# A change to a kernel

A Trainium2 kernel in raw Bass. Each change is traced through the code before it is run; then its result is given, and at the end why.

## The inputs

From the reference program:

~~~python
kernel_name = 'mk_conv_attn_hybrid_d4_conv_nchw512_r4_acbb0f'
~~~

The reference program's inputs, by name, type and shape:

~~~text
x: float32 [16, 128, 16, 16]
L0_conv_conv_w: float32 [32, 128, 1, 1]
L0_conv_conv_b: float32 [32]
L0_conv_conv_k_w: float32 [1, 2, 1, 1]
L0_conv_conv_k_b: float32 [1]
L0_conv_conv_k2_w: float32 [1, 2, 1, 1]
L0_conv_conv_k2_b: float32 [1]
L0_conv_conv_kernel_w: float32 [25, 1, 1, 1]
L0_conv_conv_kernel_b: float32 [25]
L0_conv_conv_kernel2_w: float32 [9, 1, 1, 1]
L0_conv_conv_kernel2_b: float32 [9]
L0_conv_adap_bias: float32 [32]
L0_conv_atrous_bias: float32 [32]
L0_conv_fuse_w: float32 [128, 64, 1, 1]
L0_conv_fuse_b: float32 [128]
L2_attn_Wq: float32 [128, 128]
L2_attn_bq: float32 [128]
L2_attn_Wk: float32 [128, 128]
L2_attn_bk: float32 [128]
L2_attn_Wv: float32 [128, 128]
L2_attn_bv: float32 [128]
L2_attn_Wo: float32 [128, 128]
L2_attn_bo: float32 [128]
L2_ffn_router_w: float32 [8, 128]
L2_ffn_w_gate: float32 [8, 128, 256]
L2_ffn_w_up: float32 [8, 128, 256]
L2_ffn_w_down: float32 [8, 256, 128]
L3_attn_Wq: float32 [128, 128]
L3_attn_Wkv: float32 [256, 128]
L3_ffn_Wg: float32 [128, 8]
L3_ffn_W: float32 [8, 128, 512]
L3_ffn_V: float32 [8, 128, 512]
L3_ffn_W2: float32 [8, 512, 128]
~~~

## The kernel

This version passes the check below. Parts that the changes do not touch are left out, as marked.

~~~python
from contextlib import ExitStack
import concourse.bass as bass
from concourse import mybir
F32 = mybir.dt.float32
F32R = mybir.dt.float32r
U32 = mybir.dt.uint32
I32 = mybir.dt.int32
ALU = mybir.AluOpType
ACT = mybir.ActivationFunctionType
AX_X = mybir.AxisListType.X
P = 128
N, C, H, W = 16, 128, 16, 16
PIX = H * W
TOK = N * PIX
TILES = TOK // P
GN_GROUP = C // 32
CM = 32
QUADS = P // CM
KS = 5
TAP_TILES = 9
# ... lines 21 to 25 left out
    def __init__(self, eng, sem, base=0):
        self.eng, self.sem, self.n = eng, sem, base
# ... lines 28 to 31 left out
class Kit:
    used = []
    def __init__(self, nc, ctx):
        self.nc, self.ctx = nc, ctx
    def sb(self, name, shape, dt=F32):
        return self.ctx.enter_context(self.nc.sbuf_tensor(name, shape, dt))
    def sem(self, name):
        s = self.ctx.enter_context(self.nc.semaphore(name))
        Kit.used.append(s)
        return s
class Step:
    def __init__(self, i, c, width):
        self.i, self.c, self.width = i, c, width
    def __add__(self, d):
        return Step(self.i, self.c + d, self.width)
    @property
    def n(self):
        return self.width * self.i + self.c
    @property
    def round(self):
        return self.i + self.c // self.width
    @property
    def b(self):
        return self.c % 2
    @property
    def b4(self):
        return self.c % 4
# ... lines 59 to 68 stand in the diff
            if item is None or 0 <= item < items:
# ... lines 70 to 78 stand in the diff
    numbers = sorted(s.num for s in Kit.used)
# ... lines 80 to 88 left out
def variances(nc, step, stats, tmp, out, count):
    step(nc.vector.tensor_tensor(tmp, stats[:, :, 1], stats[:, :, 4], ALU.subtract))
# ... lines 91 to 97 stand in the diff
    with ExitStack() as ctx:
        k = Kit(nc, ctx)
        xn = top.T[:].rearrange("p t c -> p (t c)")
        cw = k.sb("cw", [P, P])
        cb = k.sb("cb", [P, 1])
        fuse = k.sb("fuse", [P, P])
        ab = k.sb("ab", [2 * CM, 1])
        fb = k.sb("fb", [P, 1])
        taps = k.sb("taps", [P, 4, TAP_TILES])
        scal = k.sb("scal", [P, 6])
        gavg = top.gavg
        stats = k.sb("stats", [P, N, 6])
# ... lines 110 to 117 left out
        counts = k.sb("counts", [P, 2, TAP_TILES])
# ... lines 119 to 124 stand in the diff
        x_in = [k.sem(f"x_in{i}") for i in range(4)]
        w_in, taps_in = k.sem("w_in"), k.sem("taps_in")
        pool_chain, dve_chain = k.sem("pool_chain_a"), k.sem("dve_chain_a")
        consts_ready, pads_ready, own_ready = k.sem("consts_ready"), k.sem("pads_ready"), k.sem("own_rd")
        mean_ready, mean_ps, var_ready, var_ps = (k.sem(s) for s in ("mean_rd", "mean_ps", "var_rd", "var_ps"))
        std_ready, xn_ready = k.sem("std_ready"), k.sem("xn_ready")
        pooled_ready, g_ps, g_ready, bias_ps = (k.sem(s) for s in ("pooled_rd", "g_ps", "g_rd", "bias_ps"))
        feat_ps, feat_act, shift_ready, gk_ready = (k.sem(s) for s in ("feat_ps", "feat_act", "shift_rd", "gk_rd"))
        w_ready, conv_ps, y_ready, out_ps, out_read = (
            k.sem(s) for s in ("w_rd", "conv_ps", "y_rd", "out_ps", "out_read"))
# ... lines 135 to 140 stand in the diff
        block = ctx.enter_context(nc.Block(no_gpsimd_drain=True))
        @block.sync
        def _(sp):
            for i in range(4):
                sp.dma_start(X[:, i * (TOK // 4):(i + 1) * (TOK // 4)],
                             x_dram[:, i * (TOK // 4):(i + 1) * (TOK // 4)]).then_inc(x_in[i], 16)
            for dst, src in ((cw, cw_dram), (cb, cb_dram), (fuse, fuse_dram), (ab, ab_dram), (fb, fb_dram)):
# ... lines 148 to 153 stand in the diff
            step(nc.gpsimd.memset(top.ident[:], 1.0))
            step(nc.gpsimd.affine_select(out=top.ident[:], in_=top.ident[:], compare_op=ALU.is_equal, fill=0.0,
# ... lines 156 to 159 left out
                                         pattern=[[-GN_GROUP, P // GN_GROUP], [0, GN_GROUP]], channel_multiplier=1))
# ... lines 161 to 166 stand in the diff
            act.wait_ge(std_ready, 1)
            nc.scalar.activation(top.rstd[:], VAR, ACT.Sqrt, bias=top.eps5[:]).then_inc(std_ready, 1)
            act.wait_ge(shift_ready, 1)
# ... lines 170 to 196 left out
        def _(pe):
# ... lines 198 to 233 left out
            def fused(pair):
# ... lines 235 to 244 stand in the diff
            for pair in range(PAIRS):
                if pair + 1 < PAIRS:
                    features(pair + 1)
# ... lines 248 to 253 stand in the diff
            step = Chain(dve, dve_chain)
            nc.vector.memset(top.eps5[:], GN_EPS).then_inc(std_ready, 1)
# ... lines 256 to 323 left out
            def outputs(pair):
# ... lines 325 to 328 left out
                last.then_inc(out_read, 1)
                dve.wait_ge(out_read, pair + 1)
                for n in (2 * pair, 2 * pair + 1):
# ... lines 332 to 337 stand in the diff
# ... lines 338 to 340 left out
    X, T, ps = top.X, top.T, top.ps
# ... lines 342 to 353 left out
        mean_ready, mean_ps, var_ready, var_ps, std_ready, norm_ready = (
            k.sem(s) for s in ("b_mean_rd", "b_mean_ps", "b_var_rd", "b_var_ps", "b_std_rd", "b_norm_rd"))
        pad_ready, rows_half, rows_ready, mid_ready, tok_ps, tok_ready = (
            k.sem(s) for s in ("pad_rd", "rows_half", "rows_rd", "mid_rd", "tok_ps", "tok_rd"))
        MEAN, VAR = ps[:, 4, 0:N], ps[:, 4, N:2 * N]
        image = lambda n: X[:, bass.ds(n * PIX, PIX)]
        block = ctx.enter_context(nc.Block(no_gpsimd_drain=True))
# ... lines 361 to 396 left out
            def transpose(at, first, last):
                pe.wait_ge(mid_ready, at.n + 1)
                pe.wait_ge(tok_ready, at.n + 1)
                for half in range(2):
                    o = ps[:, at.b4, half * P:(half + 1) * P]
                    row = half * P
                    nc.tensor.matmul(o, rows[:, at.b4, row:row + P], top.ident[:], start=True, stop=False)
                    nc.tensor.matmul(o, rows[:, at.b4, row + 2 * W:row + 2 * W + P], top.ident[:], start=False,
                                     stop=False)
                    ins = nc.tensor.matmul(o, mid[:, at.b4, row:row + P], top.ident[:], start=False, stop=True)
                ins.then_inc(tok_ps, 1)
# ... lines 408 to 436 left out
def keep_warm(nc, top, products, bank, rhs=None):
# ... lines 438 to 440 left out
def prepare_norm(nc, top, block, k, tag):
    chain, var_ready, std_ready, norm_ready = (
        k.sem(f"{tag}_{s}") for s in ("ln_chain", "ln_var_rd", "ln_std_rd", "ln_rd"))
    tmp = k.sb(f"{tag}_ln_tmp", [P, TILES])
# ... lines 445 to 457 stand in the diff
    eng.sem_inc(passed, 1)
def image_loop(eng, body):
# ... lines 460 to 464 left out
class AttentionWeights:
# ... lines 466 to 473 stand in the diff
        self.bo = k.sb("bo", [P, 2, P])
        self.loaded = k.sem("attention_weights_in")
# ... lines 476 to 482 stand in the diff
def softmax_attention(nc, top, weights):
    T, ps, ident = top.T, top.ps, top.ident
    NH, HD = 8, 16
    HG = 4
    SCALE = HD ** -0.5
    ROW_MAX = HD
    with ExitStack() as ctx:
        k = Kit(nc, ctx)
        wq, wk, wv, wo = weights.wq, weights.wk, weights.wv, weights.wo
        bq, bk, bv, bo = weights.bq, weights.bk, weights.bv, weights.bo
# ... lines 493 to 497 left out
        xn = k.sb("xn_c", [P, 2, 2, C])
        xT = k.sb("xT_c", [P, 2, PIX])
# ... lines 500 to 509 left out
        prob = k.sb("prob", [P, NH, 2, PIX])
        heads_T = k.sb("heads_T", [P, 2, PIX])
# ... lines 512 to 519 stand in the diff
            k.sem(f"c_{s}") for s in ("q_rd", "k_rd", "q_low_rd", "qa_rd", "ka_rd", "kl_rd", "kb_rd", "v_rd"))
        max_ps, max_ready, maxT_ps, qb_ready, score_ps, prob_ready = (
            k.sem(f"c_{s}") for s in ("max_ps", "max_rd", "maxT_ps", "qb_rd", "score_ps", "prob_rd"))
        pv_ps, headsT_ready, heads_ps, inv_ready, heads_ready, att_ps, att_ready, out_ps, bo_added, tok_ready = (
            k.sem(f"c_{s}") for s in ("pv_ps", "headsT_rd", "heads_ps", "inv_rd", "heads_rd", "att_ps", "att_rd",
                                      "out_ps", "bo_added", "tok_rd"))
        Q = ps[:, 4, :].rearrange("p (g t) -> p g t", g=2)
        MAXT = Q
# ... lines 528 to 537 stand in the diff
# ... lines 538 to 544 left out
        def image_exists(known, ahead):
            return known is None or 0 <= known + ahead < N
        def images_up_to(n, known):
# ... lines 548 to 553 stand in the diff
            pool.wait_ge(masks_ready, 1)
# ... lines 555 to 584 left out
        def _(act):
# ... lines 586 to 603 left out
            def values(m, b, first=False):
                act.wait_ge(v_ps, m + 1)
# ... lines 606 to 612 stand in the diff
                    act.wait_ge(pv_ps, 2 * n - 1 + h // HG)
                nc.scalar.activation(prob[:, h].rearrange("p t q -> p (t q)"), ps[:, h % 2, :], ACT.Exp,
                                     scale=SCALE).then_inc(prob_ready, 1)
# ... lines 616 to 653 left out
        def _(pe):
            pe.wait_ge(w_in, 9 * 16)
            def transpose(m, b, first=False):
                pe.wait_ge(xn_ready, m + 1)
                if not first:
                    pe.wait_ge(v_ready, m)
                for t in range(2):
                    last = nc.tensor.transpose(XT[:, t * P:(t + 1) * P], xn[:, b, t, :], ident[:])
                last.then_inc(xT_ps, 1)
# ... lines 663 to 671 left out
            def project_k(m, b, first=False):
                if not first:
                    pe.wait_ge(k_ready, m)
                for g in range(2):
                    last = nc.tensor.matmul(K[:, g], wk[:, g, :], xT[:, b, :], start=True, stop=True)
                last.then_inc(k_ps, 1)
# ... lines 678 to 684 stand in the diff
# ... lines 685 to 746 left out
# ... lines 747 to 753 stand in the diff
                await_max_banks(m, h, True)
                for t in range(2):
# ... lines 756 to 761 stand in the diff
# ... lines 762 to 811 left out
        def _(dve):
# ... lines 813 to 842 left out
            def normalise(n):
# ... lines 844 to 847 left out
                nc.vector.tensor_tensor(heads[:].rearrange("p t (h d) -> p (t h) d", d=HD), h[:, :, 1:1 + HD],
                                        inv[:].unsqueeze(2).broadcast_to([P, 2 * NH, HD]),
                                        ALU.mult).then_inc(heads_ready, 1)
# ... lines 851 to 858 stand in the diff
            normed(0, 0, True)
# ... lines 860 to 899 left out
        last = nc.vector.bn_stats(top.ln_stats[:, bass.ds(t, 1), :].rearrange("p a s -> p (a s)"),
                                  top.T[:, bass.ds(t, 1), :].rearrange("p a c -> p (a c)"))
# ... lines 902 to 906 left out
class Moe:
    E, TOP = 8, 2
    SLOT_TILES = (TOP * TOK + E * (P - 1)) // P
    def __init__(self, nc, k, hidden, tag, tables):
# ... lines 911 to 916 left out
        self.xn_dram = nc.dram_tensor(f"{tag}_normed", [TOK, C], F32, kind="Internal").ap()
        rows = P * self.SLOT_TILES if self.by_slot else TOK * self.TOP
        self.y_dram = nc.dram_tensor(f"{tag}_results", [rows, C], F32, kind="Internal").ap()
# ... lines 920 to 926 left out
class WeightSplit:
    WIDTH = 512
    def __init__(self, nc, k, moe, w_in_dram):
        self.nc, self.moe, self.dram = nc, moe, w_in_dram
        self.per_expert = 2 * moe.F // self.WIDTH
        self.pieces = moe.E * self.per_expert
        self.raw = k.sb(f"{moe.tag}_raw", [P, 2, self.WIDTH])
        self.loaded = [k.sem(f"{moe.tag}_raw_in{b}") for b in range(2)]
        self.high_ready, self.low_ready = k.sem(f"{moe.tag}_w_high_rd"), k.sem(f"{moe.tag}_w_low_rd")
    def piece(self, w, i):
        e, c = divmod(i, self.per_expert)
        return w[:, e, c * self.WIDTH:(c + 1) * self.WIDTH]
    def load(self, sp, i):
        if i >= 2:
            sp.wait_ge(self.low_ready, i - 1)
        sp.dma_start(self.raw[:, i % 2, :], self.piece(self.dram, i)).then_inc(self.loaded[i % 2], 16)
    def high_on_scalar(self, act, i):
        act.wait_ge(self.loaded[i % 2], 16 * (i // 2 + 1))
        self.nc.scalar.activation(self.piece(self.moe.w_high, i), self.raw[:, i % 2, :],
                                  ACT.Copy).then_inc(self.high_ready, 1)
    def high_on_pool(self, pool, i):
        pool.wait_ge(self.loaded[i % 2], 16 * (i // 2 + 1))
        self.nc.gpsimd.tensor_copy(self.piece(self.moe.w_high, i), self.raw[:, i % 2, :]).then_inc(self.high_ready, 1)
    def low(self, eng, vector, i):
        eng.wait_ge(self.high_ready, i + 1)
        vector.tensor_tensor(self.piece(self.moe.w_low, i), self.raw[:, i % 2, :], self.piece(self.moe.w_high, i),
                             ALU.subtract).then_inc(self.low_ready, 1)
def linear_attention(nc, top, wq_dram, wkv_dram, first):
    T, ps, ident = top.T, top.ps, top.ident
    NH, HD = 8, 16
# ... lines 957 to 959 left out
    with ExitStack() as ctx:
# ... lines 961 to 969 left out
        xn = k.sb("e_xn", [P, 2, 2, C])
        xT = k.sb("e_xT", [P, 2, PIX])
# ... lines 972 to 978 left out
# ... lines 979 to 984 stand in the diff
        first_added, combined, stats_ready, var_ready, log_ready, rstd_ready, shift_ready = (
            k.sem(f"e_{s}") for s in ("first_added", "combined", "stats_rd", "var_rd", "log_rd", "rstd_rd", "shift_rd"))
        xn_ready, xT_ps, xT_ready, q_ps, kv_ps, q_parts, kv_parts, qf_ready, kf_ready = (
            k.sem(f"e_{s}") for s in ("xn_rd", "xT_ps", "xT_rd", "q_ps", "kv_ps", "q_parts", "kv_parts",
# ... lines 989 to 999 stand in the diff
            sp.dma_start(wq[:], wq_dram).then_inc(w_in, 16)
            sp.dma_start(wkv[:], wkv_dram).then_inc(w_in, 16)
# ... lines 1002 to 1027 left out
        def _(act):
# ... lines 1029 to 1051 left out
            def parts(at, first, last):
# ... lines 1053 to 1058 left out
                act.wait_ge(sum_ps, at.n + 1)
# ... lines 1060 to 1066 stand in the diff
            pe.sem_inc(xT_ps, 2)
            pe.sem_inc(sum_ps, 2)
            pe.sem_inc(out_ps, 2)
            def transpose(at, first, last):
                pe.wait_ge(xn_ready, at.n + 1)
                pe.wait_ge(q_parts, at.n + 1)
                for t in range(2):
                    ins = nc.tensor.transpose(XT(at.b)[:, t * P:(t + 1) * P], xn[:, at.b, t, :], ident[:])
                ins.then_inc(xT_ps, 1)
# ... lines 1076 to 1088 left out
                ins.then_inc(sum_ps, 1)
            def output(at, first, last):
                pe.wait_ge(sum_ready, at.n + 3)
                pe.wait_ge(heads_ready, at.n + 1)
                for t in range(2):
# ... lines 1094 to 1100 stand in the diff
                dve.sem_inc(s, 1)
            for s in (sum_ready, heads_ready, tok_ready):
                dve.sem_inc(s, 2)
# ... lines 1104 to 1160 left out
            def statistics(at, first_item, last):
                dve.wait_ge(tok_ready, at.n + 3)
# ... lines 1163 to 1169 stand in the diff
    GROUP = 4
    NEVER = 4.0 * TOK
    def group_loop(eng, body):
        groups = TILES // GROUP
# ... lines 1174 to 1179 left out
    with ExitStack() as ctx:
# ... lines 1181 to 1190 stand in the diff
        both = sb("both", [P, TILES, E])
        best = sb("best", [P, 2, TILES])
        rank = sb("rank", [P, TILES])
# ... lines 1194 to 1211 left out
        before = sb("before", [P, P])
# ... lines 1213 to 1216 left out
        found = sb("found", [P, 2, SLOT_TILES])
# ... lines 1218 to 1226 stand in the diff
        PLACE = ps[:, 4, 0:TILES * E]
# ... lines 1228 to 1249 stand in the diff
            nc.gpsimd.iota(multiples[:], pattern=[[P, TILES]], base=0, channel_multiplier=0, **whole)
            nc.gpsimd.iota(number[:], pattern=[[1, TILES]], base=1, channel_multiplier=TILES, **whole)
            nc.gpsimd.memset(ones[:], 1.0)
# ... lines 1253 to 1258 stand in the diff
                    split.low(pool, nc.gpsimd, i)
# ... lines 1260 to 1283 stand in the diff
            def columns(g, b, first, last):
                act.wait_ge(tile_ready, g + 1)
                act.wait_ge(table_ps, g + 1)
                for t in range(GROUP):
                    ins = nc.scalar.activation(column[:, b, t], tile_hot[:, b, t], ACT.Copy,
                                               scale=number[:, bass.ds(g * GROUP + t, 1)])
                ins.then_inc(column_ready, 1)
            group_loop(act, columns)
# ... lines 1292 to 1319 stand in the diff
            nc.tensor.matmul(PLACE, before[:], m, start=True, stop=True)
# ... lines 1321 to 1333 left out
# ... lines 1334 to 1353 stand in the diff
                step(nc.vector.tensor_tensor(same[:], same[:], by_expert(descending[:]), ALU.mult))
                step(nc.vector.tensor_reduce(rank[:], same[:], AX_X, ALU.max))
# ... lines 1356 to 1363 stand in the diff
            src, shift = total[:], 1
            for i in range(5):
                dst = scan[:, i % 2]
# ... lines 1367 to 1423 left out
def experts(nc, top, moe, split=None, out=None):
    ps, ident = top.ps, top.ident
# ... lines 1426 to 1430 left out
    with ExitStack() as ctx:
        k = Kit(nc, ctx)
        sb = lambda name, shape, dt=F32: k.sb(f"{tag}_{name}", shape, dt)
        sem = lambda *names: [k.sem(f"{tag}_{s}") for s in names]
        xg = sb("xg", [P, 4, C])
        xT = sb("x_high", [P, 2, P], F32R)
# ... lines 1437 to 1442 left out
        STEP = TILES // PARTS
# ... lines 1444 to 1451 left out
        xT_ps, x_high_ready, x_ready, gu_ps, silu_ready, h_ready, h_ps, hT_ready, y_ps, y_ready = sem(
            "xT_ps", "x_high_rd", "x_rd", "gu_ps", "silu_rd", "h_rd", "h_ps", "hT_rd", "y_ps", "y_rd")
# ... lines 1454 to 1460 left out
        block = ctx.enter_context(nc.Block(no_gpsimd_drain=True))
# ... lines 1462 to 1658 left out
class Top:
    def __init__(self, nc, ctx):
        k = Kit(nc, ctx)
        self.X = k.sb("X", [P, TOK])
        self.T = k.sb("T", [P, TILES, C])
        self.ps = ctx.enter_context(nc.psum_tensor("ps", [P, 8, 512], F32))
        self.ident = k.sb("ident", [P, P])
        self.pool_scratch = k.sb("pool_scratch", [P, 1])
        self.gavg = k.sb("gavg", [P, P])
        self.eps5 = k.sb("eps5", [P, 1])
# ... lines 1669 to 1671 left out
# ... lines 1672 to 1677 stand in the diff
    idx1 = np.zeros((TAP_TILES, QUADS), np.int64)
# ... lines 1679 to 1689 left out
    fuse = i["L0_conv_fuse_w"].reshape(C, 2 * CM).T
    out = {
        "x": i["x"].transpose(1, 0, 2, 3).reshape(C, TOK),
        "cw": np.tile(i["L0_conv_conv_w"].reshape(CM, C).T, (1, QUADS)),
        "cb": np.tile(i["L0_conv_conv_b"].reshape(CM, 1), (QUADS, 1)),
        "fuse": np.tile(fuse, (2, 1)),
# ... lines 1696 to 1711 left out
    out |= {
# ... lines 1713 to 1716 left out
        "bq": as_partitions(heads_apart(i["L2_attn_bq"][None], 0, 2)),
# ... lines 1718 to 1723 stand in the diff
# ... lines 1724 to 1732 left out
def program(nc, d, out):
# ... lines 1734 to 1740 stand in the diff
                sp, *[d[n] for n in ("wq", "wk", "wv", "wo", "bq", "bk", "bv", "bo")]))
# ... lines 1742 to 1744 left out
        second = Moe(nc, Kit(nc, ctx), 512, "f", None)
        with ExitStack() as layer:
            k = Kit(nc, layer)
# ... lines 1748 to 1760 stand in the diff
# ... lines 1761 to 1770 left out
~~~

## The check

Each version is built for the chip and then run in the instruction-level simulator with its race detector on. The run must end, and the outputs must be finite and agree with the reference within bounds. A version can fail by a data race, a semaphore race, a deadlock, NaN or inf, wrong values, a read of memory that it has not written, or a refusal by the build. The simulator fills memory that was never written with NaN and refuses most reads of bytes that still belong to an earlier tile.

## Change 1, to the kernel above

~~~diff
--- before.py
+++ after.py
@@ -59,10 +59,10 @@
     @property
     def reuses(self):
         return not (isinstance(self.i, int) and self.c < self.width)
-def pipeline(eng, stages, items, width=4):
+def pipeline(eng, stages, items, width=4, unrolled=False):
     lags = [lag for lag, _ in stages]
     start, end = max(lags) + width, items - 1 + min(lags)
-    rounds = (end - start) // width
+    rounds = 0 if unrolled else (end - start) // width
     def step(at, known=None):
         for lag, body in stages:
             item = None if known is None else known - lag
@@ -70,9 +70,10 @@
                 body(at + -lag, item == 0, item == items - 1)
     for s in range(min(lags), start):
         step(Step(0, s, width), s)
-    with eng.Fori(0, rounds) as i:
-        for c in range(width):
-            step(Step(i, start + c, width))
+    if rounds:
+        with eng.Fori(0, rounds) as i:
+            for c in range(width):
+                step(Step(i, start + c, width))
     for s in range(start + width * rounds, items + max(lags)):
         step(Step(0, s, width), s)
 def clear_semaphores(nc):
@@ -91,7 +92,8 @@
     step(nc.vector.scalar_tensor_tensor(tmp, tmp, 0.25, tmp, ALU.mult, ALU.mult))
     step(nc.vector.tensor_tensor(out, stats[:, :, 2], stats[:, :, 5], ALU.add))
     return nc.vector.scalar_tensor_tensor(out, out, 1.0 / count, tmp, ALU.mult, ALU.add)
-def adaptive_conv(nc, top, x_dram, cw_dram, cb_dram, fuse_dram, ab_dram, fb_dram, taps_dram, scal_dram):
+def adaptive_conv(nc, top, x_dram, cw_dram, cb_dram, fuse_dram, ab_dram, fb_dram, taps_dram, scal_dram,
+                  router_drams, wo_T_dram, bo_dram):
     X, ps = top.X, top.ps
     PAIRS = N // 2
     GRID = H + KS - 1
@@ -119,6 +121,13 @@
         gk = k.sb("gk", [P, 2, N, TAP_TILES])
         cbias = k.sb("cbias", [P, 1])
         own = k.sb("own_channel", [P, CM])
+        raw_routers = k.sb("raw_routers", [P, 2, Moe.E])
+        wo_T = k.sb("wo_T", [P, P])
+        bo = k.sb("bo_column", [P, 1])
+        bo_wide = k.sb("bo_wide", [P, P])
+        average = k.sb("average", [P, P])
+        router_in, average_ready, bo_ready, centre_ps, centred, fold_ps, folded = (
+            k.sem(s) for s in ("router_in", "average_rd", "bo_rd", "centre_ps", "centred", "fold_ps", "folded"))
         wdiag = k.sb("wdiag", [P, 2, 2, TAP_TILES, 2, CM])
         fmap = k.sb("fmap", [P, 2, 2, GRID * GRID])
         y = k.sb("y_conv", [P, 2, PIX])
@@ -135,6 +144,8 @@
         FEAT = lambda a: ps[:, a, 0:GRID * GRID]
         Y = lambda pair: ps[:, 2 + pair % 2, 0:PIX]
         OUT = lambda pair, a: ps[:, 4 + 2 * (pair % 2) + a, 0:PIX]
+        CENTRE = ps[:, 7, PIX:PIX + 2 * Moe.E]
+        FOLD = ps[:, 7, PIX + 2 * Moe.E:PIX + 4 * Moe.E]
         MEAN, VAR = ps[:, 4, 0:N], ps[:, 4, N:2 * N]
         G, BIAS = ps[:, 5, 0:N], ps[:, 5, N:N + 1]
         image = lambda n: slice(n * PIX, (n + 1) * PIX)
@@ -148,6 +159,10 @@
                 sp.dma_start(dst[:], src).then_inc(w_in, 16)
             sp.dma_start(taps[:], taps_dram).then_inc(taps_in, 16)
             sp.dma_start(scal[:], scal_dram.partition_broadcast(P)).then_inc(taps_in, 16)
+            for i in range(2):
+                sp.dma_start(raw_routers[:, i, :], router_drams[i]).then_inc(router_in, 16)
+            sp.dma_start(wo_T[:], wo_T_dram).then_inc(router_in, 16)
+            sp.dma_start(bo[:], bo_dram).then_inc(router_in, 16)
         @block.gpsimd
         def _(pool):
             step = Chain(pool, pool_chain)
@@ -161,6 +176,10 @@
             nc.gpsimd.affine_select(out=gv, in_=gv, compare_op=ALU.is_ge, fill=0.0, base=GN_GROUP - 1,
                                     pattern=[[GN_GROUP, P // GN_GROUP], [0, GN_GROUP]],
                                     channel_multiplier=-1).then_inc(consts_ready, 1)
+            nc.gpsimd.memset(average[:], 1.0 / C).then_inc(average_ready, 1)
+            step(nc.gpsimd.memset(bo_wide[:], 1.0))
+            pool.wait_ge(router_in, 4 * 16)
+            nc.gpsimd.tensor_scalar(bo_wide[:], bo_wide[:], bo[:], None, ALU.mult).then_inc(bo_ready, 1)
         @block.scalar
         def _(act):
             act.wait_ge(var_ps, 1)
@@ -235,10 +254,26 @@
                 pe.wait_ge(y_ready, pair + 1)
                 if pair >= 2:
                     pe.wait_ge(out_read, pair - 1)
+                if pair == 1:
+                    pe.wait_ge(centred, 1)
+                if pair == 3:
+                    pe.wait_ge(folded, 1)
                 for a in range(2):
                     rows = slice(2 * CM * a, 2 * CM * (a + 1))
                     last = nc.tensor.matmul(OUT(pair, a), fuse[rows, :], y[rows, pair % 2, :], start=True, stop=True)
                 last.then_inc(out_ps, 1)
+            def centre_routers():
+                pe.wait_ge(router_in, 4 * 16)
+                pe.wait_ge(average_ready, 1)
+                nc.tensor.matmul(CENTRE, average[:], raw_routers[:].rearrange("p l e -> p (l e)"),
+                                 start=True, stop=True).then_inc(centre_ps, 1)
+            def fold_routers():
+                pe.wait_ge(centred, 1)
+                pe.wait_ge(bo_ready, 1)
+                pe.wait_ge(out_read, 2)
+                nc.tensor.matmul(FOLD[:, 0:Moe.E], wo_T[:], top.routers[:, 0, :], start=True, stop=True)
+                nc.tensor.matmul(FOLD[:, Moe.E:], bo_wide[:], top.routers[:, 0, :], start=True,
+                                 stop=True).then_inc(fold_ps, 1)
             pe.wait_ge(pads_ready, 1)
             features(0)
             keep_warm(nc, top, 3, 7, xn)
@@ -248,6 +283,10 @@
                 if pair >= 1:
                     fused(pair - 1)
                 convolve(pair)
+                if pair == 1:
+                    centre_routers()
+                if pair == 3:
+                    fold_routers()
             fused(PAIRS - 1)
         @block.vector
         def _(dve):
@@ -332,6 +371,15 @@
                     nc.vector.bn_stats(top.gn_stats[:, n, :], X[:, image(n)])
             stationary(0)
             for pair in range(PAIRS):
+                if pair == 2:
+                    dve.wait_ge(centre_ps, 1)
+                    nc.vector.tensor_tensor(top.routers[:].rearrange("p l e -> p (l e)"),
+                                            raw_routers[:].rearrange("p l e -> p (l e)"), CENTRE,
+                                            ALU.subtract).then_inc(centred, 1)
+                if pair == 4:
+                    dve.wait_ge(fold_ps, 1)
+                    nc.vector.tensor_copy(top.wo_router[:], FOLD[:, 0:Moe.E])
+                    nc.vector.tensor_copy(top.bo_router[:], FOLD[:, Moe.E:]).then_inc(folded, 1)
                 if pair + 1 < PAIRS:
                     stationary(pair + 1)
                 if pair >= 1:
@@ -445,13 +493,13 @@
     def on_vector(dve):
         step = Chain(dve, chain)
         step(channel_means(nc, step, top.ln_stats, top.ln_mean[:]))
-        variances(nc, step, top.ln_stats, tmp[:], top.ln_rstd[:], C).then_inc(var_ready, 1)
+        variances(nc, step, top.ln_stats, tmp[:], top.ln_std[:], C).then_inc(var_ready, 1)
         dve.wait_ge(std_ready, 1)
-        nc.vector.reciprocal(top.ln_rstd[:], top.ln_rstd[:]).then_inc(norm_ready, 1)
+        nc.vector.reciprocal(top.ln_rstd[:], top.ln_std[:]).then_inc(norm_ready, 1)
         dve.wait_ge(norm_ready, 1)
     def on_scalar(act):
         act.wait_ge(var_ready, 1)
-        nc.scalar.activation(top.ln_rstd[:], top.ln_rstd[:], ACT.Sqrt, bias=top.eps5[:]).then_inc(std_ready, 1)
+        nc.scalar.activation(top.ln_std[:], top.ln_std[:], ACT.Sqrt, bias=top.eps5[:]).then_inc(std_ready, 1)
     return on_vector, on_scalar
 def wait_apart(eng, sem, value, passed):
     eng.wait_ge(sem, value)
@@ -466,8 +514,8 @@
     def __init__(self, k):
         self.wq = k.sb("wq", [P, 2, P])
         self.wk = k.sb("wk", [P, 2, P])
-        self.wv = k.sb("wv", [P, P])
-        self.wo = k.sb("wo", [P, P])
+        self.wv = k.sb("wv", [P, C + Moe.E])
+        self.wo = k.sb("wo", [P, C + Moe.E])
         self.bq = k.sb("bq", [P, 2])
         self.bk = k.sb("bk", [P, 2])
         self.bv = k.sb("bv", [P, 1])
@@ -476,7 +524,9 @@
     def load(self, sp, wq, wk, wv, wo, bq, bk, bv, bo):
         for dst, src in ((self.wq, wq), (self.wk, wk)):
             sp.dma_start(dst[:].rearrange("p g c -> p (g c)"), src).then_inc(self.loaded, 16)
-        for dst, src in ((self.wv, wv), (self.wo, wo), (self.bq, bq), (self.bk, bk), (self.bv, bv)):
+        for dst, src in ((self.wv, wv), (self.wo, wo)):
+            sp.dma_start(dst[:, 0:C], src).then_inc(self.loaded, 16)
+        for dst, src in ((self.bq, bq), (self.bk, bk), (self.bv, bv)):
             sp.dma_start(dst[:], src).then_inc(self.loaded, 16)
         for t in range(2):
             sp.dma_start(self.bo[:, t, :], bo.partition_broadcast(P)).then_inc(self.loaded, 16)
@@ -512,8 +562,8 @@
         inv = k.sb("inv", [P, 2 * NH])
         heads = k.sb("heads", [P, 2, P])
         att = k.sb("att", [P, PIX])
-        masks_ready, chain, chain2, zeros_ready, passed_pool = (
-            k.sem(f"c_{s}") for s in ("masks", "chain", "chain2", "zeros", "passed_pool"))
+        masks_ready, chain, chain2, zeros_ready, passed_pool, routers_in = (
+            k.sem(f"c_{s}") for s in ("masks", "chain", "chain2", "zeros", "passed_pool", "routers_in"))
         xn_ready, xT_ps, xT_ready, q_ps, k_ps, v_ps = (
             k.sem(f"c_{s}") for s in ("xn_rd", "xT_ps", "xT_rd", "q_ps", "k_ps", "v_ps"))
         q_ready, k_ready, q_low_ready, qa_ready, ka_ready, kl_ready, kb_ready, v_ready = (
@@ -528,10 +578,11 @@
         K = ps[:, 5, :].rearrange("p (g t) -> p g t", g=2)
         PV = ps[:, 6, :].rearrange("p (g t) -> p g t", g=2)
         HEADS = ps[:, 6, :].rearrange("p (t g c) -> p t g c", t=2, g=2)
+        VW = C + Moe.E
         ATT = ps[:, 6, 0:PIX]
-        OUT = ps[:, 6, PIX:2 * PIX]
+        OUT = ps[:, 6, 512 - 2 * VW:512].rearrange("p (t c) -> p t c", t=2)
         XT = ps[:, 7, 0:PIX]
-        V = ps[:, 7, PIX:2 * PIX]
+        V = ps[:, 7, 512 - 2 * VW:512].rearrange("p (t c) -> p t c", t=2)
         block = ctx.enter_context(nc.Block(no_gpsimd_drain=True))
         norm_on_vector, norm_on_scalar = prepare_norm(nc, top, block, k, "c")
         def periods(eng, body):
@@ -548,6 +599,8 @@
             return n if known is None else min(n, N)
         @block.gpsimd
         def _(pool):
+            nc.gpsimd.tensor_copy(wv[:, C:], top.routers[:, 0, :])
+            nc.gpsimd.tensor_copy(wo[:, C:], top.wo_router[:]).then_inc(routers_in, 1)
             nc.gpsimd.memset(vaug[:, 1], 0.0).then_inc(chain2, 1)
             pool.wait_ge(chain2, 1)
             nc.gpsimd.memset(vaug[:, 1, :, :, 0:1], 1.0).then_inc(zeros_ready, 1)
@@ -606,7 +659,12 @@
                 if not first:
                     act.wait_ge(pv_ps, 2 * m - 2)
                 nc.scalar.activation(vaug[:, b, :, :, 1:1 + HD],
-                                     V.rearrange("p (t h d) -> p t h d", t=2, d=HD), ACT.Copy).then_inc(v_ready, 1)
+                                     V[:, :, 0:C].rearrange("p t (h d) -> p t h d", d=HD), ACT.Copy)
+                for t in range(2):
+                    tile = bass.ds(2 * m + t, 1)
+                    last = nc.scalar.activation(top.logits_in[:, tile, :].rearrange("p t e -> p (t e)"), V[:, t, C:],
+                                                ACT.Copy, scale=top.ln_std[:, tile])
+                last.then_inc(v_ready, 1)
             def exps(n, h, known):
                 act.wait_ge(score_ps, NH * n + h + 1)
                 if known != 0:
@@ -678,7 +736,7 @@
             def project_v(m, b):
                 pe.wait_ge(xT_ready, m + 1)
                 for t in range(2):
-                    last = nc.tensor.matmul(V[:, t * P:(t + 1) * P], xT[:, b, t * P:(t + 1) * P], wv[:],
+                    last = nc.tensor.matmul(V[:, t, :], xT[:, b, t * P:(t + 1) * P], wv[:],
                                             start=True, stop=True)
                 last.then_inc(v_ps, 1)
             def await_max_banks(m, h, first=False):
@@ -747,7 +805,7 @@
             def output(n):
                 pe.wait_ge(att_ready, n + 1)
                 for t in range(2):
-                    last = nc.tensor.matmul(OUT[:, t * C:(t + 1) * C], att[:, t * P:(t + 1) * P], wo[:],
+                    last = nc.tensor.matmul(OUT[:, t, :], att[:, t * P:(t + 1) * P], wo[:],
                                             start=True, stop=True)
                 last.then_inc(out_ps, 1)
             def two_maxima(m, b, h):
@@ -756,6 +814,7 @@
                     for a in range(2):
                         max_scores(m, b, h + a, t)
             keep_warm(nc, top, 4, 6)
+            pe.wait_ge(routers_in, 1)
             transpose(0, 0, True)
             project_q(0, 0, True)
             project_k(0, 0, True)
@@ -851,8 +910,10 @@
             def add_output(n):
                 dve.wait_ge(out_ps, n + 1)
                 dve.wait_ge(bo_added, n + 1)
-                t = T[:, bass.ds(2 * n, 2), :].rearrange("p t c -> p (t c)")
-                nc.vector.tensor_tensor(t, OUT, t, ALU.add).then_inc(tok_ready, 1)
+                tiles = bass.ds(2 * n, 2)
+                nc.vector.tensor_tensor(T[:, tiles, :], OUT[:, :, 0:C], T[:, tiles, :], ALU.add)
+                nc.vector.tensor_tensor(top.logits[:, tiles, :], OUT[:, :, C:], top.logits_in[:, tiles, :],
+                                        ALU.add).then_inc(tok_ready, 1)
             def statistics(n):
                 dve.wait_ge(tok_ready, n + 1)
                 token_statistics(nc, top, n)
@@ -979,6 +1040,7 @@
         kv = k.sb("e_kv", [P, 2, AW])
         inv = k.sb("e_inv", [P, 2, 2, NH])
         heads = k.sb("e_heads", [P, 2, 2, C])
+        tT = k.sb("e_tT", [P, 2, PIX])
         w_in, chain_pool, own_ready, ones_ready = (
             k.sem(f"e_{s}") for s in ("w_in", "chain_pool", "own_rd", "ones_rd"))
         gathered = [k.sem(f"e_gathered{b}") for b in range(4)]
@@ -989,11 +1051,15 @@
                                       "qf_rd", "kf_rd"))
         sum_ps, sum_ready, out_ps, inv_ready, heads_ready, tok_ready = (
             k.sem(f"e_{s}") for s in ("sum_ps", "sum_rd", "out_ps", "inv_rd", "heads_rd", "tok_rd"))
+        tT_ps, tT_ready, logit_ps, logit_ready = (
+            k.sem(f"e_{s}") for s in ("tT_ps", "tT_rd", "logit_ps", "logit_rd"))
         XT = lambda b: ps[:, 4 * b, 0:PIX]
         Q = lambda b: ps[:, 4 * b, PIX:2 * PIX]
         KV = lambda b: ps[:, 4 * b + 1, :].rearrange("p (t w c) -> p t w c", t=2, w=2)
         SUM = lambda b: ps[:, 4 * b + 2, 0:AW]
+        TT = lambda b: ps[:, 4 * b + 2, PIX:2 * PIX]
         OUT = lambda b: ps[:, 4 * b + 3, 0:2 * AW].rearrange("p (t c) -> p t c", t=2)
+        LOGITS = lambda b: ps[:, 4 * b + 3, 512 - 2 * Moe.E:512]
         block = ctx.enter_context(nc.Block(no_gpsimd_drain=True))
         @block.sync
         def _(sp):
@@ -1060,7 +1126,17 @@
                 nc.scalar.activation(k_exp[:], KV(at.b)[:, :, 0, :], ACT.Exp)
                 nc.scalar.activation(k_pos[:], KV(at.b)[:, :, 0, :], ACT.Relu)
                 nc.scalar.activation(v[:, at.b, :, 0:C], KV(at.b)[:, :, 1, :], ACT.Copy).then_inc(kv_parts, 1)
-            pipeline(act, [(-1, transposed), (0, parts), (-2, normed), (-3, rstds)], N, 4)
+            act.sem_inc(logit_ps, 2)
+            def tokens_transposed(at, first, last):
+                act.wait_ge(tT_ps, at.n + 1)
+                act.wait_ge(logit_ps, at.n + 1)
+                nc.scalar.activation(tT[:, at.b, :], TT(at.b), ACT.Copy).then_inc(tT_ready, 1)
+            def logits(at, first, last):
+                act.wait_ge(logit_ps, at.n + 3)
+                nc.scalar.activation(top.logits[:, bass.ds(2 * at.n, 2), :].rearrange("p t e -> p (t e)"),
+                                     LOGITS(at.b), ACT.Copy).then_inc(logit_ready, 1)
+            pipeline(act, [(-1, transposed), (0, parts), (-2, normed), (-3, rstds), (5, logits),
+                           (4, tokens_transposed)], N, 2)
         @block.tensor
         def _(pe):
             pe.wait_ge(w_in, 2 * 16)
@@ -1094,7 +1170,24 @@
                     ins = nc.tensor.matmul(OUT(at.b)[:, t, :], q[:, at.b, t * P:(t + 1) * P], kv[:, at.b, :],
                                            start=True, stop=True)
                 ins.then_inc(out_ps, 1)
-            pipeline(pe, [(-1, transpose), (0, project), (2, output), (1, sum_tokens)], N, 2)
+            pe.sem_inc(tT_ready, 2)
+            pe.sem_inc(logit_ready, 2)
+            def transpose_tokens(at, first, last):
+                pe.wait_ge(tok_ready, at.n + 3)
+                pe.wait_ge(tT_ready, at.n + 1)
+                for t in range(2):
+                    ins = nc.tensor.transpose(TT(at.b)[:, t * P:(t + 1) * P],
+                                              T[:, bass.ds(2 * at.n + t, 1), :].rearrange("p t c -> p (t c)"), ident[:])
+                ins.then_inc(tT_ps, 1)
+            def token_logits(at, first, last):
+                pe.wait_ge(tT_ready, at.n + 3)
+                pe.wait_ge(logit_ready, at.n + 1)
+                for t in range(2):
+                    ins = nc.tensor.matmul(LOGITS(at.b)[:, t * Moe.E:(t + 1) * Moe.E], tT[:, at.b, t * P:(t + 1) * P],
+                                           top.routers[:, 1, :], start=True, stop=True)
+                ins.then_inc(logit_ps, 1)
+            pipeline(pe, [(4, transpose_tokens), (-1, transpose), (0, project), (2, output), (5, token_logits),
+                          (1, sum_tokens)], N, 2, True)
         @block.vector
         def _(dve):
             for s in (qf_ready, kf_ready):
@@ -1163,7 +1256,7 @@
                 token_statistics(nc, top, at.n)
             pipeline(dve, [(-2, shifts), (0, features), (1, sums), (-3, combine_first), (-3, moments),
                            (2, normalise), (3, add_tokens), (3, statistics)], N, 4)
-def route(nc, top, moe, router_dram, w_out_dram, split=None):
+def route(nc, top, moe, w_out_dram, split=None, constant=None):
     T, ps, ident = top.T, top.ps, top.ident
     E, SLOT_TILES = moe.E, moe.SLOT_TILES
     TABLE = SLOT_TILES + SLOT_TILES % 2
@@ -1181,10 +1274,10 @@
         k = Kit(nc, ctx)
         sb = lambda name, shape, dt=F32: k.sb(f"{tag}_{name}", shape, dt)
         sem = lambda *names: [k.sem(f"{tag}_{s}") for s in names]
-        router = sb("router", [P, E])
+        logits = top.logits
         xn = top.X[:].rearrange("p (t c) -> p t c", c=C)
-        xT = sb("xT", [P, 2, GROUP * P])
-        logits = sb("logits", [P, TILES, E])
+        ln_shift = sb("ln_shift", [P, TILES])
+        moment = sb("moment", [P, 2, TILES])
         rest = sb("rest", [P, TILES, E])
         same = sb("same", [P, TILES, E])
         chosen = sb("chosen", [P, 2, TILES, E])
@@ -1218,9 +1311,9 @@
         token = sb("token", [P, SLOT_TILES])
         empty = sb("empty", [P, SLOT_TILES])
         target = sb("target", [P, SLOT_TILES])
-        router_in, xn_stored, chain, chain_pool, consts_ready = sem(
-            "router_in", "xn_stored", "chain", "chain_pool", "consts_rd")
-        xn_ready, xT_ps, xT_ready, logit_ps, logit_ready = sem("xn_rd", "xT_ps", "xT_rd", "logit_ps", "logit_rd")
+        xn_stored, chain, chain_pool, consts_ready = sem("xn_stored", "chain", "chain_pool", "consts_rd")
+        var_ready, std_ready, rstd_ready, shift_ready = sem("ln_var_rd", "ln_std_rd", "ln_rstd_rd", "ln_shift_rd")
+        xn_even, xn_odd = sem("xn_even", "xn_odd")
         gap_ready, ratio_ready, both_ready, count_ps, row_ready, table_ps = sem(
             "gap_rd", "ratio_rd", "both_rd", "count_ps", "row_rd", "table_ps")
         part_ready, tile_ready, column_ready = sem("part_rd", "tile_rd", "column_rd")
@@ -1228,22 +1321,30 @@
         TOTAL = ps[:, 4, TILES * E:2 * TILES * E]
         FOUND = ps[:, 5:7, 0:TABLE]
         block = ctx.enter_context(nc.Block(no_gpsimd_drain=True))
-        norm_on_vector, norm_on_scalar = prepare_norm(nc, top, block, k, tag)
         @block.sync
         def _(sp):
-            sp.dma_start(router[:], router_dram).then_inc(router_in, 16)
-            groups = moe.xn_dram.rearrange("(p g t) c -> g p t c", p=P, t=GROUP)
-            for g in range(TILES // GROUP):
-                sp.wait_ge(xn_ready, g + 1)
-                sp.dma_start(groups[g], xn[:, g * GROUP:(g + 1) * GROUP, :]).then_inc(xn_stored, 16)
             sp.dma_start(moe.w_out[:], w_out_dram).then_inc(moe.weights_in, 16)
             if split is not None:
                 for i in range(split.pieces):
                     split.load(sp, i)
+            groups = moe.xn_dram.rearrange("(p g t) c -> g p t c", p=P, t=GROUP)
+            for g in range(TILES // GROUP):
+                sp.wait_ge((xn_even, xn_odd)[g % 2], g // 2 + 1)
+                sp.dma_start(groups[g], xn[:, g * GROUP:(g + 1) * GROUP, :]).then_inc(xn_stored, 16)
             sp.wait_ge(xn_stored, 16 * (TILES // GROUP))
         @block.gpsimd
         def _(pool):
             step = Chain(pool, chain_pool)
+            stats = top.ln_stats
+            difference, spread = moment[:, 0, :], moment[:, 1, :]
+            nc.gpsimd.tensor_tensor(spread, stats[:, :, 2], stats[:, :, 5], ALU.add)
+            nc.gpsimd.tensor_tensor(top.ln_mean[:], stats[:, :, 1], stats[:, :, 4], ALU.add)
+            step(nc.gpsimd.tensor_tensor(difference, stats[:, :, 1], stats[:, :, 4], ALU.subtract))
+            nc.gpsimd.tensor_scalar(spread, spread, 1.0 / C, None, ALU.mult)
+            nc.gpsimd.tensor_scalar(difference, difference, 0.5, None, ALU.mult)
+            step(nc.gpsimd.tensor_scalar(top.ln_mean[:], top.ln_mean[:], 0.5, None, ALU.mult))
+            step(nc.gpsimd.tensor_tensor(difference, difference, difference, ALU.mult))
+            nc.gpsimd.tensor_tensor(top.ln_std[:], spread, difference, ALU.add).then_inc(var_ready, 1)
             whole = dict(allow_small_or_imprecise_dtypes=True)
             nc.gpsimd.iota(up_to[:], pattern=[[1, P]], base=0, channel_multiplier=0, **whole)
             nc.gpsimd.iota(descending[:], pattern=[[-1, E]], base=E, channel_multiplier=0, **whole)
@@ -1253,6 +1354,12 @@
             step(nc.gpsimd.memset(before[:], 1.0))
             nc.gpsimd.affine_select(out=before[:], in_=before[:], compare_op=ALU.is_ge, fill=0.0, base=-1,
                                     pattern=[[1, P]], channel_multiplier=-1).then_inc(consts_ready, 1)
+            pool.wait_ge(rstd_ready, 1)
+            for g in range(1, TILES // GROUP, 2):
+                for t in range(g * GROUP, (g + 1) * GROUP):
+                    ins = nc.gpsimd.tensor_scalar(xn[:, t, :], T[:, t, :], top.ln_mean[:, t:t + 1],
+                                                  top.ln_rstd[:, t:t + 1], ALU.subtract, ALU.mult)
+                ins.then_inc(xn_odd, 1)
             if split is not None:
                 for i in range(split.pieces):
                     split.high_on_pool(pool, i)
@@ -1260,24 +1367,14 @@
                 pool.wait_ge(split.low_ready, split.pieces)
         @block.scalar
         def _(act):
-            norm_on_scalar(act)
-            act.sem_inc(logit_ready, 2)
-            def copy_group(g, b):
-                act.wait_ge(xT_ps, g + 1)
-                act.wait_ge(logit_ps, g + 1)
-                nc.scalar.activation(xT[:, b, :], ps[:, b, :], ACT.Copy).then_inc(xT_ready, 1)
-            def copy_logits(g, b):
-                act.wait_ge(logit_ps, g + 3)
-                nc.scalar.activation(logits[:, bass.ds(g * GROUP, GROUP), :].rearrange("p t e -> p (t e)"),
-                                     ps[:, 2 + b, 0:GROUP * E], ACT.Copy).then_inc(logit_ready, 1)
-            copy_group(0, 0)
-            with act.Fori(0, TILES // GROUP // 2 - 1) as i:
-                for b in range(2):
-                    copy_group(2 * i + b + 1, 1 - b)
-                    copy_logits(2 * i + b, b)
-            copy_group(TILES // GROUP - 1, 1)
-            copy_logits(TILES // GROUP - 2, 0)
-            copy_logits(TILES // GROUP - 1, 1)
+            act.wait_ge(var_ready, 1)
+            nc.scalar.activation(top.ln_std[:], top.ln_std[:], ACT.Sqrt, bias=top.eps5[:]).then_inc(std_ready, 1)
+            act.wait_ge(shift_ready, 1)
+            for g in range(0, TILES // GROUP, 2):
+                for t in range(g * GROUP, (g + 1) * GROUP):
+                    ins = nc.scalar.activation(xn[:, t, :], T[:, t, :], ACT.Identity, bias=ln_shift[:, t:t + 1],
+                                               scale=top.ln_rstd[:, t:t + 1])
+                ins.then_inc(xn_even, 1)
             act.wait_ge(gap_ready, 1)
             nc.scalar.activation(ratio[:], rank[:], ACT.Exp).then_inc(ratio_ready, 1)
             act.sem_inc(column_ready, 2)
@@ -1292,28 +1389,6 @@
         @block.tensor
         def _(pe):
             keep_warm(nc, top, 3, 7)
-            pe.wait_ge(router_in, 16)
-            pe.sem_inc(logit_ps, 2)
-            pe.sem_inc(xT_ready, 2)
-            def transpose_group(g):
-                pe.wait_ge(xn_ready, g + 1)
-                pe.wait_ge(xT_ready, g + 1)
-                for t in range(GROUP):
-                    last = nc.tensor.transpose(ps[:, g % 2, t * P:(t + 1) * P], xn[:, g * GROUP + t, :], ident[:])
-                last.then_inc(xT_ps, 1)
-            def logits_group(g):
-                b = g % 2
-                pe.wait_ge(xT_ready, g + 3)
-                pe.wait_ge(logit_ready, g + 1)
-                for t in range(GROUP):
-                    last = nc.tensor.matmul(ps[:, 2 + b, t * E:(t + 1) * E], xT[:, b, t * P:(t + 1) * P],
-                                            router[:], start=True, stop=True)
-                last.then_inc(logit_ps, 1)
-            transpose_group(0)
-            for g in range(TILES // GROUP):
-                if g + 1 < TILES // GROUP:
-                    transpose_group(g + 1)
-                logits_group(g)
             pe.wait_ge(consts_ready, 1)
             pe.wait_ge(both_ready, 1)
             m = both[:].rearrange("p t e -> p (t e)")
@@ -1334,20 +1409,11 @@
         @block.vector
         def _(dve):
             step = Chain(dve, chain)
-            norm_on_vector(dve)
-            with dve.Fori(0, 2) as i:
-                for t in range(TILES // 2):
-                    tile = i * (TILES // 2) + t
-                    ins = nc.vector.tensor_scalar(
-                        xn[:, bass.ds(tile, 1), :].rearrange("p t c -> p (t c)"),
-                        T[:, bass.ds(tile, 1), :].rearrange("p t c -> p (t c)"),
-                        top.ln_mean[:, bass.ds(tile, 1)], top.ln_rstd[:, bass.ds(tile, 1)], ALU.subtract, ALU.mult)
-                    if t % GROUP == GROUP - 1:
-                        ins.then_inc(xn_ready, 1)
             dve.wait_ge(consts_ready, 1)
-            dve.wait_ge(logit_ready, TILES // GROUP + 2)
             by_tile = lambda ap: ap.unsqueeze(2).broadcast_to([P, TILES, E])
             by_expert = lambda ap: ap.unsqueeze(1).broadcast_to([P, TILES, E])
+            if constant is not None:
+                step(nc.vector.tensor_tensor(logits[:], logits[:], by_expert(constant[:]), ALU.add))
             for c, left in enumerate((logits, rest)):
                 step(nc.vector.tensor_reduce(best[:, c], left[:], AX_X, ALU.max))
                 step(nc.vector.tensor_tensor(same[:], left[:], by_tile(best[:, c]), ALU.is_equal))
@@ -1356,8 +1422,14 @@
                 step(nc.vector.tensor_tensor(chosen[:, c], by_expert(descending[:]), by_tile(rank[:]), ALU.is_equal))
                 if c == 0:
                     step(nc.vector.scalar_tensor_tensor(rest[:], chosen[:, 0], -1e30, logits[:], ALU.mult, ALU.add))
+                    dve.wait_ge(std_ready, 1)
+                    nc.vector.reciprocal(top.ln_rstd[:], top.ln_std[:]).then_inc(rstd_ready, 1)
+                    dve.wait_ge(rstd_ready, 1)
+                    nc.vector.scalar_tensor_tensor(ln_shift[:], top.ln_mean[:], -1.0, top.ln_rstd[:], ALU.mult,
+                                                   ALU.mult).then_inc(shift_ready, 1)
             nc.vector.tensor_tensor(both[:], chosen[:, 0], chosen[:, 1], ALU.add).then_inc(both_ready, 1)
-            nc.vector.tensor_tensor(rank[:], best[:, 1], best[:, 0], ALU.subtract).then_inc(gap_ready, 1)
+            step(nc.vector.tensor_tensor(rank[:], best[:, 1], best[:, 0], ALU.subtract))
+            nc.vector.tensor_tensor(rank[:], rank[:], top.ln_rstd[:], ALU.mult).then_inc(gap_ready, 1)
             dve.wait_ge(count_ps, 1)
             flat = lambda ap: ap.rearrange("p t e -> p (t e)")
             step(nc.vector.tensor_copy(flat(total[:]), TOTAL))
@@ -1672,6 +1744,12 @@
         self.ln_stats = k.sb("ln_stats", [P, TILES, 6])
         self.ln_mean = k.sb("ln_mean", [P, TILES])
         self.ln_rstd = k.sb("ln_rstd", [P, TILES])
+        self.ln_std = k.sb("ln_std", [P, TILES])
+        self.routers = k.sb("routers", [P, 2, Moe.E])
+        self.wo_router = k.sb("wo_router", [P, Moe.E])
+        self.bo_router = k.sb("bo_router", [P, Moe.E])
+        self.logits_in = k.sb("logits_in", [P, TILES, Moe.E])
+        self.logits = k.sb("logits", [P, TILES, Moe.E])
 def layouts(i):
     import numpy as np
     i = {k: np.asarray(v) for k, v in i.items()}
@@ -1718,6 +1796,8 @@
         "bk": as_partitions(heads_apart(i["L2_attn_bk"][None], 0, 2)),
         "bv": i["L2_attn_bv"][:, None],
         "bo": i["L2_attn_bo"],
+        "bo_column": i["L2_attn_bo"][:, None],
+        "wo_T": i["L2_attn_Wo"].T,
         "lin_wq": i["L3_attn_Wq"].T,
         "lin_wkv": i["L3_attn_Wkv"].T,
     }
@@ -1734,7 +1814,8 @@
     Kit.used.clear()
     with ExitStack() as ctx:
         top = Top(nc, ctx)
-        adaptive_conv(nc, top, *[d[n] for n in ("x", "cw", "cb", "fuse", "ab", "fb", "taps", "scal")])
+        adaptive_conv(nc, top, *[d[n] for n in ("x", "cw", "cb", "fuse", "ab", "fb", "taps", "scal")],
+                      (d["d_router"], d["f_router"]), d["wo_T"], d["bo_column"])
         with ExitStack() as attention:
             weights = AttentionWeights(Kit(nc, attention))
             box_conv(nc, top, lambda sp: weights.load(
@@ -1748,13 +1829,13 @@
             first = Moe(nc, k, 256, "d", first_tables)
             first.allocate_lists(k)
             with ExitStack() as routing:
-                route(nc, top, first, d["d_router"], d["d_out"], WeightSplit(nc, Kit(nc, routing), first, d["d_in"]))
+                route(nc, top, first, d["d_out"], WeightSplit(nc, Kit(nc, routing), first, d["d_in"]), top.bo_router)
             with ExitStack() as running:
                 experts(nc, top, first, WeightSplit(nc, Kit(nc, running), second, d["f_in"]))
         linear_attention(nc, top, d["lin_wq"], d["lin_wkv"], first)
         with ExitStack() as layer:
             second.allocate_lists(Kit(nc, layer))
-            route(nc, top, second, d["f_router"], d["f_out"])
+            route(nc, top, second, d["f_out"])
             experts(nc, top, second, out=out)
 def kernel(**inputs):
     import concourse.bacc as _bacc
~~~

### Trace

1. Hunks in order.
- `pipeline`: adds `unrolled`; `Fori` is emitted only if `rounds` is nonzero.
- `adaptive_conv`: new SBUF tiles and seven semaphores. CENTRE is bank 7 columns 256..271, FOLD 272..287. Four DMAs, Pool `average`/`bo_wide`, two PE functions, two DVE insertions.
- `prepare_norm`: the deviation goes to `top.ln_std`.
- `AttentionWeights` and `softmax_attention`: `wv`, `wo` are 136 wide; V and OUT are columns 240..511 of banks 7 and 6; `routers_in`, `logits_in`, `logits` are added.
- `linear_attention`: `e_tT`; TT in banks 2/6 columns 256..511; LOGITS in banks 3/7 columns 496..511; four semaphores; ACT width 4 to 2; PE unrolled.
- `route`: router matmuls removed; variance on Pool, normalisation on ACT and Pool, stores after the loads.
- `Top`, `layouts`, `program`: new tiles, `bo_column`, `wo_T`, new arguments.

2. `pipeline`. PE has lags -1..5 and width 2: start 7, rounds 0, so it runs range(-1,7) and range(7,21). ACT has lags -3..5: start 7, end 12, rounds 2, then range(11,21). Loop steps are 7..10; items reach s+3=13 and s-5=2, all valid. `b` is `c % 2`, stable over width 2. `b4` would not be stable, and ACT's `normed` and `rstds` are left out; whether they use it cannot be settled here.

3. Does CENTRE collide in bank 7? OUT(odd,1) is bank 7. Centring is issued after `convolve(1)`, and only `keep_warm`, on PE itself, wrote there before. `fused(1)` waits `centred`. FOLD waits `out_read >= 2`, so the read of OUT(1) is over; `fused(3)` waits `folded`. Both FOLD matmuls use start=True in one bank; the second clears bits, not data, and nothing accumulates. Closed.

4. Can those waits form a cycle? DVE pair 2 waits `centre_ps`, issued at the end of PE pair 1. PE pair 2 then needs `centred`, the first DVE act of pair 2. DVE pair 4 waits `fold_ps`, which needs two `outputs`. The DVE loop's tail is partly left out, so their exact trip is not printed; nothing shown puts `outputs(1)` after trip 4.

5. Algebra. `average` gives each router's column mean, so x·centred times rstd is the normalised logit. In softmax, V's extra columns hold xn·r, and `scale=top.ln_std[:, tile]` restores x·r. `wo_router` adds the attention part and `constant` adds bo·r. `bo_wide[k,m] = bo[k]` makes the product equal in every partition. Index 0 is `d_router`, index 1 `f_router`, matching their uses. rstd is positive, so the choice is unchanged, and `rank` is multiplied by rstd before Exp. The orientation of `wo` in `layouts` is left out; `wo_T[c,d] = Wo[d,c]` is right if `wo` is Wo itself.

6. Who writes the extra weight columns? Pool copies into `wv[:, C:]` and `wo[:, C:]` and increments `routers_in`; PE waits for 1 before `transpose(0, 0, True)`. The sources were written in an earlier block. The DMAs write only `[:, 0:C]`, and their count is 2+2+3+2 = 9, which matches `9 * 16`.

7. V begins at 512-272 = 240 while XT ends at 256, so 16 columns overlap. Is either one live when the other is written? `transpose(m)` waits `v_ready >= m`, so V(m-1) was read. `project_v(m)` waits `xT_ready >= m+1`, so XT(m) was copied out. `v_ready` now sits on the later logits activation, behind the `vaug` copy in ACT's FIFO. Bank 6: `output(n)` waits `att_ready`. The next ATT comes after PV, which already covers the whole bank; its waits are left out, but it overlapped the old OUT too. `tok_ready` follows both DVE reads.

8. `ln_std` is a pointer read on ACT after ACT's own Sqrt. The wait on `v_ps` leads back through `xT_ready` and `xn_ready` to the normalisation, which waited `std_ready`. So a completion semaphore lies between them.

9. Linear attention, semaphores. ACT primes `logit_ps` with 2 before its only waits. PE primes `tT_ready` and `logit_ready` with 2 before its own waits. For item 0: `tT_ready >= 1` passes on the prime, `tT_ready >= 3` needs the first copy. Item 2 needs 3 to reuse TT slot 0. Counts are consistent, and later increments of each come from one engine in order.

10. TT against SUM. At PE step s, `transpose_tokens(s-4)` uses the bank of SUM(s-2). It waits for the tok_ready of s-4, on DVE step s-1, where `sums(s-2)` is listed before `add_tokens(s-4)`. So SUM was read. Then `sum_tokens(s)` at step s+1 follows `token_logits(s-4)`, which waits until TT(s-4) was copied. Both directions are ordered.

11. LOGITS against OUT. `token_logits(s-5)` at step s shares a bank with OUT(s-3). The earlier wait in that step on token s-4 follows DVE `normalise(s-3)`. Ordered. The other way: `output(s-1)` at step s+1 writes the bank that ACT `logits(s-5)` reads. The waits before it are tok_ready s-3, tT_ready s-5, xn_ready s+2, q_parts s, the unseen waits of project, sum_ready s-1 and heads_ready s-3. ACT reaches the visible ones before `logits(s-5)` or independently of it. No printed wait covers that read.

12. How serious is step 11? The columns are disjoint, 0..2·AW-1 against 496..511, so no byte is shared. The Trainium skill's PSUM page says engines collide when they access one bank and quadrant at once. `output(s-1)` also follows `sum_tokens(s-1)`, DVE's `sums(s-1)` and project(s+1), all after `token_logits(s-5)`. The ACT read is 16 columns and the next thing after `rstds`. Overlap in time looks unlikely, but this is a real exposure if bank conflicts are judged by order alone.

13. Cycle check of the new stages. PE step s needs DVE step s-1 and ACT step s-1; ACT step s needs PE step s and DVE step s. `logits(s-5)` on ACT step s needs `token_logits(s-5)` of PE step s, which needs the ACT copy of step s-1. No cycle.

14. `route`. Pool's variance equals `variances`: (s2+s5)/C plus (difference/2)². `spread` and `ln_mean` are each followed by a stepped instruction, and every core keeps its own partitions. Then `var_ready`, Sqrt, `std_ready`, reciprocal, `rstd_ready`, `shift_ready` form a chain. ACT writes groups 0,2,4,6 and Pool 1,3,5,7; SP waits `g // 2 + 1` on the matching semaphore. SP's loads wait `low_ready`, from Pool after its normalisation, which needs no store. No cycle. DVE reads `logits`, written in a previous block.

15. Space: `Top` grows by 128+64+32+32+1024+1024 = 2304 bytes; `route` drops 4096 and more. The total cannot be formed; growth is small.

16. Weighing. No certain fault appears. The riskiest new access is OUT(s-1) beside the LOGITS(s-5) read, closed only by disjoint columns and the long dependent path, not by a wait. Next are ACT's width and `wo`'s orientation in unseen lines. Bank 7's V/XT overlap is closed by `pe.wait_ge(v_ready, m)`. The forecast is a pass, with a bank conflict as the main alternative.

Verdict before the run: it passes the check (chance of passing: 66 in 100).

### Result

The version failed with a data race.

~~~text
PsumBankConflict: PSUM bank conflict (core 0): PE WRITE(ps) and the earlier Activation READ(ps) both use PSUM bank 3, partitions 0-31, and nothing orders them: the earlier instruction is Activation instruction #716 and engine PE is only synchronized with Activation instructions through #713.
Prior Instruction I-9517 : ACT Activation wait:S[e_logit_ps]>=3 out=[dt.float32@logits_set:[[256, 128], [1, 16]]] in=[dt.float32@ps_set+2032:[[4096, 128], [1, 16]], 0, 1, 0] func=ActivationFunctionType.Copy  update:S[e_logit_rd]++1
Current Instruction I-9977 :  PE Matmult wait:S[e_heads_rd]>=5 out=[dt.float32@ps_set+1536:[[4096, 128], [1, 136]]] in=[dt.float32@e_kv_set:[[272, 128], [1, 136]], dt.float32@e_q_set:[[512, 128], [1, 128]]] start_tensor_calc=True stop_tensor_calc=True tile_size=(128, 128) tile_position=(0, 0) 
~~~

## Trying a fix

Step 11 named it. `e_heads_rd>=5` marks `output(4)`, writing OUT in PSUM bank 3; `e_logit_ps>=3` marks `logits(0)`, whose read at 2032 shares that bank. `output(n)` needs `logit_ready` at n - 1: the two primed increments plus those of items 0 to n - 4.

~~~diff
--- before.py
+++ after.py
@@ -1165,4 +1165,6 @@
                 ins.then_inc(sum_ps, 1)
             def output(at, first, last):
+                if at.n >= 4:
+                    pe.wait_ge(logit_ready, at.n - 1)
                 pe.wait_ge(sum_ready, at.n + 3)
                 pe.wait_ge(heads_ready, at.n + 1)
~~~

The PE pipeline is unrolled, so `at.n` is a plain integer and the condition is settled at build. `output(n)` now follows the ACT read of LOGITS(n-4), which needs only work of PE step n+1 or earlier, while `output(n)` is in step n+2, so no cycle appears. TT against SUM is already ordered both ways. What remains is the width-2 ACT loop, if unseen stages use `b4`, and values not yet compared. A pass is likely. Chance of passing: 85 in 100.

The patched version passed the check.

The run confirms that the new wait orders `output(n)` after the ACT read of `LOGITS` for item n - 4; the patched version was not run on a chip. The patch cures the fault and adds no order beyond what the bank needs. The forecast's claim of no cycle leaned partly on left-out lines, such as those of `normed` and `rstds`; the run ended.

## Why change 1 failed

The rule is the checker's, from its message: accesses by two engines to the same PSUM bank and partitions must be ordered, whatever columns they use. Before the change `LOGITS` did not exist, so ACT had no such read to make in that bank; reuse of `OUT` was likely covered by `heads_ready`, which `output` still awaits.

The Trainium skill's PSUM page says overlapping TensorE writes and ScalarE reads of one bank and quadrant raise `PSUM_COLLISION` and mostly give wrong data, disjoint columns included. A chip is therefore exposed whenever the two overlap in time; that timing was not run.

The trace in hindsight. Step 11 found the exact pair and ended "No printed wait covers that read".

Step 12 then discounted it: "Overlap in time looks unlikely". The long path orders `output(s-1)` after `token_logits(s-5)`, but no edge on it leads from the completion of ACT's `logits(s-5)` to PE: the message has PE synchronized with ACT only through #713, and that read is #716. The check includes a race detector, which judges order and not likelihood.

Step 16 was false in calling the access "closed only by disjoint columns and the long dependent path". The PSUM page cited in step 12 says a different address in the same bank and quadrant still collides, so columns close nothing. "No certain fault appears" fails for the same reason.

The other doubts in step 16, ACT's width and the orientation of `wo`, lie in lines that the repair leaves alone, and the patched version passed.

To carry over. When a new PSUM region shares a bank and partitions with another stage's region, look, for each pair of accesses by two engines, for a completion wait, or a chain of them, from the earlier access to the later. Disjoint columns, or a path that does not prove the completion of the earlier access, give no such order.
